# A change to a kernel

A Trainium2 kernel in raw Bass. Each change is traced through the code before it is run; then its result is given, and at the end why.

## The inputs

From the reference program:

~~~python
kernel_name = 'mk_decoder_preln_d2_seqx_r8_1fea44'
~~~

The reference program's inputs, by name, type and shape:

~~~text
x: float32 [4, 256, 256]
ctx_1024: float32 [4, 256, 128]
L0_attn_Wq: float32 [256, 256]
L0_attn_Wk: float32 [64, 256]
L0_attn_Wv: float32 [64, 256]
L0_attn_Wo: float32 [256, 256]
L0_xattn_in_proj_w: float32 [256, 128]
L0_xattn_conv_w: float32 [256, 1, 4]
L0_xattn_conv_b: float32 [256]
L0_xattn_x_proj_w: float32 [40, 256]
L0_xattn_dt_proj_w: float32 [256, 8]
L0_xattn_dt_proj_b: float32 [256]
L0_xattn_A_log: float32 [256, 16]
L0_xattn_D: float32 [256]
L0_ffn_gate_w: float32 [704, 256]
L0_ffn_up_w: float32 [704, 256]
L0_ffn_down_w: float32 [256, 704]
L0_ffn_gate_s: float32 [704]
L0_ffn_up_s: float32 [704]
L0_ffn_down_s: float32 [256]
L1_attn_w_qkv: float32 [3072, 256]
L1_attn_w_o: float32 [256, 2048]
L1_attn_qn_g: float32 [128]
L1_attn_qn_b: float32 [128]
L1_attn_kn_g: float32 [128]
L1_attn_kn_b: float32 [128]
L1_xattn_in_proj_w: float32 [256, 128]
L1_xattn_conv_w: float32 [256, 4]
L1_xattn_conv_b: float32 [256]
L1_xattn_x_proj_w: float32 [40, 256]
L1_xattn_dt_proj_w: float32 [256, 8]
L1_xattn_dt_proj_b: float32 [256]
L1_xattn_A_log: float32 [256, 16]
L1_xattn_D: float32 [256]
L1_ffn_Wr: float32 [32, 256]
L1_ffn_br: float32 [32]
L1_ffn_W1: float32 [32, 128, 256]
L1_ffn_W2: float32 [32, 256, 128]
L1_ffn_Ws1: float32 [256, 256]
L1_ffn_Ws2: float32 [256, 256]
~~~

## The kernel

This version passes the check below. Parts that the changes do not touch are left out, as marked.

~~~python
from contextlib import ExitStack
import concourse.bass as bass
import numpy as np
from concourse import mybir
F32 = mybir.dt.float32
BF16 = mybir.dt.bfloat16
F32R = mybir.dt.float32r
I32 = mybir.dt.int32
ALU = mybir.AluOpType
ACT = mybir.ActivationFunctionType
AX = mybir.AxisListType
P = 128
B, S, HID = 4, 256, 256
T = B * S
NT = T // P
HC = HID // P
DM, DI, DS, DC, DR = 128, 256, 16, 4, 8
# ... lines 18 to 40 left out
PK_DB = PK_CB + DT
# ... lines 42 to 55 left out
class Chain:
    def __init__(self, eng, sem):
        self.eng, self.sem, self.n = eng, sem, 0
    def step(self, ins):
        self.n += 1
        ins.then_inc(self.sem, 1)
        return self.n
    def wait(self, mark=None):
        self.eng.wait_ge(self.sem, self.n if mark is None else mark)
    def link(self, ins):
        self.step(ins)
        self.wait()
def build(nc, io, out):
    ctx = ExitStack()
    with ctx:
        def sb(name, shape, dt=F32):
            return ctx.enter_context(nc.sbuf_tensor(name, shape, dt))
        def sem(name):
            return ctx.enter_context(nc.semaphore(name))
        X = sb("X", [P, NT, HID])
        hidden_base = nc.sbuf_base
        H = sb("H", [P, NT, HID])
        hT = sb("hT", [P, HC, T])
        ctx_base = -(-nc.sbuf_base // 32) * 32
        ctxp = sb("ctxp", [P, B, S + DC - 1])
        pk_base = -(-nc.sbuf_base // 32) * 32
        pkb = sb("pkb", [P, PK_N])
        pk = [pkb, pkb]
        skip = sb("skip", [P, 2, DT])
        dtw = [sb(f"dtw{l}", [DR, DI]) for l in range(2)]
        LW = [pk[l][:, PK_CW:PK_CW + DC * DI].rearrange("p (k n) -> p k n", k=DC) for l in range(2)]
        scan_base = nc.sbuf_base
        DEL = sb("DEL", [P, DT, T])
        DU = sb("DU", [P, DT, T])
        ACC = sb("ACC", [P, DT, T])
        U = ACC
        dA = [sb(f"dA{s}", [P, DT, T]) for s in range(2)]
        hS = [sb(f"hS{s}", [P, DT, T]) for s in range(2)]
        BCb = [sb(f"BCb{s}", [P, 2, HALF]) for s in range(SB_LOADS)]
        def ring(tiles, g):
            k = g % RING
            flat = tiles[k // 2][:].rearrange("p d t -> p (d t)")
            return flat[:, DT * HALF * (k % 2):DT * HALF * (k % 2) + DT * HALF].rearrange("p (d t) -> p d t", d=DT)
        def qring(tiles, q):
            k = q % (HRING if tiles is hS else DRING)
            flat = tiles[k // 4][:].rearrange("p d t -> p (d t)")
            return flat[:, DT * S * (k % 4):DT * S * (k % 4) + DT * S].rearrange("p (d t) -> p d t", d=DT)
        def qbc(q):
            k = q % BRING
            flat = BCb[k // 2][:].rearrange("p r t -> p (r t)")
            return flat[:, 2 * S * (k % 2):2 * S * (k % 2) + 2 * S].rearrange("p (r t) -> p r t", r=2)
        batch = lambda b: slice(S * b, S * b + S)
        pair = lambda pr: slice(HALF * pr, HALF * pr + HALF)
        prep = lambda k: (k // 2, k % 2)
        def split(name, place, shape):
            return nc.alloc_sbuf_tensor_at(name, shape, F32R, offset=scan_base + place * DT * T * 4)
        def part(name, shape, offset):
            return nc.alloc_sbuf_tensor_at(name, shape, F32R, offset=offset)
        w1_homes = [pk_base, scan_base + 4 * DT * T * 6 + 4096, scan_base + 4 * DT * T * 4,
                    scan_base + 4 * DT * T * 4 + 4096, scan_base + 4 * DT * T * 7 + 4096 * 3, ctx_base]
        W1h = [part(f"W1h{n}", [P, HC, 512], w1_homes[n]) for n in range(6)]
        H1h = [part(f"H1h{hf}", [P, HC, HALF], hidden_base + 4096 * hf) for hf in range(2)]
        H1l = part("H1l", [P, HC, T], hidden_base + 4 * NT * HID)
        hTh, hTl = split("hTh", 0, [P, HC, T]), split("hTl", 1, [P, HC, T])
        MHh, MHl = split("MHh", 2, [P, 2, T]), split("MHl", 3, [P, 2, T])
        Wh, Wl = split("Wh", 4, [P, WRING, 512]), split("Wl", 5, [P, WRING, 512])
        negA = sb("negA", [P, DT * DS])
        cbh = sb("cbh", [P, DT])
        ident = sb("ident", [P, P])
        identb = sb("identb", [P, P], BF16)
        mask0 = sb("mask0", [P, W0 + P], BF16)
        mask1 = sb("mask1", [P, 3 * P], BF16)
        tabs = sb("tabs", [P, 6, 2, D1])
        lnst = sb("lnst", [P, NT, 6])
# ... lines 130 to 135 stand in the diff
        WO1 = WA[:, 0:H1 * HID].rearrange("p (h n) -> p h n", h=H1)
        fsc = sb("fsc", [P, 3, NI])
        dsc = sb("dsc", [P, HID])
        wb_base = nc.sbuf_base
        WB = sb("WB", [P, HC, NQ1 + 2 * NK1])
        WQKV0 = WB[:, 0, 0:HC * NQKV0].rearrange("p (c n) -> p c n", c=HC)
        WO0 = WB[:, 0, HC * NQKV0:HC * NQKV0 + HC * HID].rearrange("p (c n) -> p c n", c=HC)
        WE = [WB[:, 0, 512 * s:512 * s + 512] for s in range(WRING)]
        WS = [WB[:, 1, 512 * s:512 * s + 512] for s in range(2)]
        WRT = WB[:, 1, 1024:1024 + HC * E].rearrange("p (c e) -> p c e", c=HC)
        BR = WB[0:E, 1, 1024 + HC * E:1024 + HC * E + 1]
        W1l = part("W1l", [P, HC, NQ1 + 2 * NK1], wb_base)
        wmean = sb("wmean", [P, HC, H1 + KV1])
        arena = sb("arena", [P, 48 * 256])
        kb = 256
        def ar(k0, n):
            return arena[:, int(k0 * kb):int(k0 * kb) + n]
        Q0 = ar(0, NT * NQKV0).rearrange("p (t n) -> p t n", t=NT)
        RA = ar(12, NT * NQK0).rearrange("p (t n) -> p t n", t=NT)
        RB = ar(22, NT * NQK0).rearrange("p (t n) -> p t n", t=NT)
        SQ0 = ar(12, NT * NQKV0)
        K40 = ar(12, NT * KV0 * P).rearrange("p (t g n) -> p t g n", t=NT, g=KV0)
        cos0 = ar(32, 2 * NQK0).rearrange("p (h n) -> p h n", h=2)
        sin0 = ar(35, 2 * NQK0).rearrange("p (h n) -> p h n", h=2)
        qT0 = ar(32, KV0 * T).rearrange("p (g t) -> p g t", g=KV0)
        kT0 = ar(40, KV0 * T).rearrange("p (g t) -> p g t", g=KV0)
        TH0 = [ar(12 + 2.5 * i, 2 * (W0 + P)).rearrange("p (r n) -> p r n", r=2) for i in range(2)]
        PT0 = [WB[:, 1, 4 * S * i:4 * S * i + 4 * S].rearrange("p (r k q) -> p r k q", r=2, k=2) for i in range(2)]
        st0 = ar(30, 4 * NT * NQKV0 // D0).rearrange("p (i n) -> p i n", i=4)
        V0 = ar(20, NT * (2 * D0 + 1)).rearrange("p (t n) -> p t n", t=NT)
        rden0 = sb("rden0", [P, 4])
        O0 = tabs.rearrange("p a b c -> p (a b c)")[:, 0:S]
        aT0 = hT
        QK0, QKV0 = Q0[:, :, 0:NQK0], Q0.rearrange("p t (n d) -> p (t n) d", d=D0)
        nh0 = NT * NQKV0 // D0
        heads0 = lambda a: a.unsqueeze(2).broadcast_to([P, nh0, D0])
        tb0 = lambda a: a.rearrange("p (b h) n -> p b h n", h=2)
        def temps(k):
            if k == 1:
                two = lambda a: a.rearrange("p (d t) -> p d t", d=DT)
                return (two(ar(38, 1024)), two(ar(42, 1024)), two(WB[:, 0, 2048:3072]), ar(46, 512)[0:DR + 2 * DS, :])
            i = k % 2
            return (ring(hS, 2 * i), ring(hS, 2 * i + 1), ring(dA, 2 + i), ring(dA, i)[0:DR + 2 * DS, 0, :])
        WDN = ar(40, NI * HID).rearrange("p (i n) -> p i n", i=NI)
        hid0 = ar(0, NI * T).rearrange("p (i t) -> p i t", i=NI)
        fth = [ar(24 + 2 * s, 512) for s in range(2)]
        ft1 = [ar(28 + 2 * s, 512) for s in range(2)]
        rope1 = ar(32, 8 * D1).rearrange("p (i h d) -> p i h d", i=4, h=2)
        gains = ar(36, 8 * D1).rearrange("p (i d) -> p i d", i=8)
        SQ = ar(0, 1024).rearrange("p (t n) -> p t n", t=2)
        JA = [ar(4 + 8 * s, 1024).rearrange("p (t n) -> p t n", t=2) for s in range(2)]
        JB = ar(8, 1024).rearrange("p (t n) -> p t n", t=2)
        KT = [ar(16 + 4 * s, 1024).rearrange("p (h q) -> p h q", h=KV1) for s in range(2)]
        QT = [ar(24 + 4 * s, 1024).rearrange("p (h q) -> p h q", h=REP1) for s in range(2)]
        V1 = [ar(32 + 4 * s, 1024).rearrange("p (t n) -> p t n", t=2) for s in range(2)]
        P1 = [ar(40 + 1.5 * s, 384) for s in range(2)]
        PT1 = [ar(43 + 1.5 * s, 384) for s in range(2)]
        aT1 = [ar(46 + s, 256) for s in range(2)]
        jst = sb("jst", [P, 2, 3, 8])
        nm1 = sb("nm1", [P, 2, 2])
        sum1 = sb("sum1", [P, 2, 2])
        rc1 = sb("rc1", [P, 2, 2])
        job_bank = lambda j: 2 if j == 1 else 0
# ... lines 199 to 232 left out
        names = """act_chain dve_chain pool_chain init lw_ready conv_mm conv_tanh u_half u_ready xdbl_mm xdbl_copied bc_stored0 bc_stored1
            dtpre_mm sp_abs sp_max sp_exp sp_one sp_ln delta_ready du_ready skip_ready da_cols_zero da_ready dbu_ready scan_done c_ready acc_mm y_out
            ln_mv ln_rstd ln_h ln_tr_mm ln_tr_act ln_tr_dve qkv0_mm qkv0_copied rope0_cos rope0_sin rope0_add rope0_mean rope0_rot rope0_sq rope0_rs rope0_done v0_ready k4_ready tr0_mm tr0_copied
            s0_mm s0_tanh s0_exp pv0_mm pv0_copied pv0_tr at0_den at0_ready a_tr_mm a_tr_act a_tr_dve o0_mm x_new fsc_ready gate_tanh gate_h gate_mm gate_t nega_exp nega_ready pt0_fill
# ... lines 237 to 247 left out
        TR_LNS = [0, 2, 3, 5]
# ... lines 249 to 255 left out
        def _(sp):
            sp.dma_start(ctxp[:], io["ctxp"]).then_inc(ld["ctx"], 16)
            sp.dma_start(pk[0][:], io["pk0"]).then_inc(ld["pk0"], 16)
            sp.dma_start(X[:], xr).then_inc(ld["x"], 16)
# ... lines 260 to 274 left out
                sp.dma_start(BCb[g % SB_LOADS][:].rearrange("p r t -> p (r t)"), src).then_inc(ld_bc[g % SB_LOADS], 16)
            def load_bq(q):
                b, n = q // DS, q % DS
                sp.wait_ge(s[f"bc_stored{b // 2}"], 32)
                sp.wait_ge(s["c_ready"], LAYER_STEPS + max(q - BRING + 1, 0))
                src = bcq_dram[b, n].rearrange("r t -> (r t)").partition_broadcast(P)
                sp.dma_start(qbc(q).rearrange("p r t -> p (r t)"), src).then_inc(ld_bq[q % BRING], 16)
            sp.dma_start(WO0, io["wo0"]).then_inc(ld["wo0"], 16)
            for g in range(SB_LOADS):
                load_bc(g)
            for g in range(SB_LOADS, 8):
                load_bc(g)
            sp.wait_ge(s["delta_ready"], 2)
            sp.wait_ge(s["sp_exp"], 2)
            sp.wait_ge(s["nega_exp"], 1)
            sp.dma_start(pk[1][:], io["pk1"]).then_inc(ld["pk1"], 16)
            sp.dma_start(dtw[1][:], io["dtw1"]).then_inc(ld["pk1"], 16)
            sp.dma_start(WA[:, 0:HC * 2 * INTER], io["ffn"]).then_inc(ld["ffn"], 16)
            sp.dma_start(fsc[:, 0:2, :], io["fsc"]).then_inc(ld["ffn"], 16)
            sp.dma_start(dsc[:], io["dsc"]).then_inc(ld["ffn"], 16)
            for g in range(8, LAYER_STEPS):
                load_bc(g)
            sp.wait_ge(s["o0_mm"], 2)
            sp.dma_start(WDN, io["wdn"]).then_inc(ld["wdn"], 16)
            sp.dma_start(rope1, io["rope1"]).then_inc(ld["rope1"], 16)
            sp.dma_start(gains, io["gains"]).then_inc(ld["rope1"], 16)
            sp.dma_start(WB[:], io["wqkv1"]).then_inc(ld["wqkv1"], 16)
            for q in range(QSTEPS):
                load_bq(q)
            sp.wait_ge(s["job_mm"], len(JOB))
            sp.wait_ge(s["v_mm"], B)
            for i in range(2):
                sp.dma_start(WS[i], io["we"][E + i]).then_inc(ld["shared"], 16)
            sp.dma_start(WRT, io["wrt"]).then_inc(ld["route"], 16)
            sp.dma_start(BR, io["br"]).then_inc(ld["route"], 16)
            for e in range(WRING):
                sp.dma_start(WE[e], io["we"][e]).then_inc(ld_we[e], 16)
            sp.wait_ge(s["gate_stored"], 16)
            for e in range(WRING):
                sp.dma_start(GB[e], gate_dram[e].partition_broadcast(P)).then_inc(ld_gb[e], 16)
            with sp.Fori(1, E // WRING, 1) as i:
                for k in range(WRING):
                    sp.wait_ge(s["m_lo"], WRING * i + (k - WRING + 3))
                    sp.dma_start(WE[k], io["we"][bass.ds(WRING * i + k, 1)].rearrange("a p n -> (a p) n")).then_inc(ld_we[k], 16)
                    sp.dma_start(GB[k], gate_dram[bass.ds(WRING * i + k, 1)].rearrange("a t -> (a t)").partition_broadcast(P)).then_inc(ld_gb[k], 16)
            for hf in range(2):
                sp.wait_ge(s["x_new"], XN_GATE1 + 1 + hf)
                sp.dma_start(outr[:, 4 * hf:4 * hf + 4, :], X[:, 4 * hf:4 * hf + 4, :]).then_inc(s["out_done"], 16)
            sp.wait_ge(s["out_done"], 32)
        W1_V, W1_K = 5, 4
        W1_ORDER = [W1_V, W1_K, 0, 1, 2, 3]
        @block.gpsimd
        def _(pool):
            gp = nc.gpsimd
            ch = Chain(pool, s["pool_chain"])
            gp.memset(mhalf[:], -0.5).then_inc(s["init"], 1)
            floor = float(np.exp(np.float32(-SOFTCAP)))
            for i in range(2):
                gp.memset(PT0[i][:, :, 0, W0:S], floor).then_inc(s["pt0_fill"], 1)
                gp.memset(PT0[i][:, :, 1, 0:P], floor).then_inc(s["pt0_fill"], 1)
            pool.wait_ge(s["init"], 1)
            def ln_rstd(L, halves=(0, 1)):
                for hf in halves:
# ... lines 338 to 344 stand in the diff
                    pool.wait_ge(s["dbu_ready"], LAYER_STEPS + q + 2)
                pool.wait_ge(ld_bq[q % BRING], bq_count(q))
                h = qring(hS, q)
                gp.tensor_tensor(h, h, qbc(q)[:, 1:2, :].broadcast_to([P, DT, S]), ALU.mult).then_inc(s["c_ready"], 1)
            def zero_cols(l, slot):
                k = 3 if l else 0
                if slot == 0:
                    for pr in range(2 if l else 1):
                        pool.wait_ge(s[f"bc_stored{pr}"], 16 * (l + 1))
                    pool.wait_ge(s["dtpre_mm"], k + 1)
                else:
                    pool.wait_ge(s["delta_ready"], k + 1)
                gp.memset(dA[slot][:].rearrange("p d (b s) -> p (d b) s", b=B)[:, :, 0:1], 0.0).then_inc(s["da_cols_zero"], 1)
            ln_rstd(0)
            zero_cols(0, 0)
            zero_cols(0, 1)
            def times_c(g):
                pool.wait_ge(s["scan_done"], g + 1)
                pool.wait_ge(s["dbu_ready"], g + 2)
                pool.wait_ge(ld_bc[g % SB_LOADS], 16 * (g // SB_LOADS + 1))
                h = ring(hS, g)
                gp.tensor_tensor(h, h, BCb[g % SB_LOADS][:, 1:2, :].broadcast_to([P, DT, HALF]), ALU.mult).then_inc(s["c_ready"], 1)
            for g in POOL_STEPS:
                if g == 6:
                    pool.wait_ge(s["rope0_done"], 1)
                    gp.memset(V0[:, :, D0:D0 + 1], 1.0).then_inc(s["pt0_fill"], 1)
                times_c(g)
            ln_rstd(1)
            ln_rstd(2)
            pool.wait_ge(ld["wdn"], 16)
            pool.wait_ge(ld["ffn"], 48)
            for i in range(NI):
                m = mlen(i)
                gp.tensor_tensor(WDN[0:m, i, :], WDN[0:m, i, :], dsc[0:m, :], ALU.mult).then_inc(s["wdn_ready"], 1)
            pool.wait_ge(s["w1_mean"], 1)
            for c in range(HC):
                w = WB[:, c, 0:NQ1 + NK1].rearrange("p (h d) -> p h d", d=D1)
                gp.tensor_tensor(w, w, wmean[:, c, :].unsqueeze(2).broadcast_to([P, H1 + KV1, D1]), ALU.add).then_inc(s["w1_centered"], 1)
            def w1_low(k):
                n = W1_ORDER[k]
                pool.wait_ge(s["w1_hi"], k + 1)
                w = WB[:, :, 512 * n:512 * n + 512]
                gp.tensor_tensor(W1l[:, :, 512 * n:512 * n + 512], w, W1h[n][:].bitcast(F32), ALU.subtract).then_inc(s["w1_lo"], 1)
            zero_cols(1, 0)
            w1_low(0)
            for q in range(2):
                times_cq(q)
            w1_low(1)
            for q in range(2, 5):
                times_cq(q)
            w1_low(2)
            for q in range(5, 8):
                times_cq(q)
            ln_rstd(3, (0,))
            for q in range(8, Q_IN_FFN):
                times_cq(q)
            w1_low(3)
            w1_low(4)
            ln_rstd(3, (1,))
            w1_low(5)
            def job(j):
                pool.wait_ge(s["job_sum"], j + 1)
                st = jst[:, j % 2]
                ch.link(gp.tensor_scalar(st[:, 1, :], st[:, 0, :], 1.0 / D1, 1e-5, ALU.mult, ALU.add))
                gp.tensor_tensor(st[:, 2, :], st[:, 1, :], mhalf[:], ALU.pow).then_inc(s["job_rstd"], 1)
# ... lines 410 to 415 left out
            ln_rstd(4)
            def w_low(x, src):
                slot = x % WRING
                gp.tensor_tensor(Wl[:, slot, :], src, Wh[:, slot, :].bitcast(F32), ALU.subtract).then_inc(s["w_lo"], 1)
            def hid_low(p):
                gp.tensor_tensor(MHl[:, p, :], MH[p], MHh[:, p, :].bitcast(F32), ALU.subtract).then_inc(s["m_lo"], 1)
# ... lines 422 to 424 left out
            ln_rstd(5)
            pool.wait_ge(s["h_hi"], 2)
            z = slice(512, 1024)
            gp.tensor_tensor(hTl[:, :, z], hT[:, :, z], hTh[:, :, z].bitcast(F32), ALU.subtract).then_inc(s["h_lo_pool"], 1)
# ... lines 429 to 447 left out
        def _(act):
            sc = nc.scalar
            ch = Chain(act, s["act_chain"])
            def conv_tanh(k, d):
# ... lines 452 to 456 left out
                sc.activation(DEL[:, d, pair(pr)], ps[:, CONV_BANK[l] + 2 * pr + d, :], ACT.Tanh,
                              bias=cbh[:, d:d + 1], scale=0.5).then_inc(s["conv_tanh"], 1)
            def u_half(k, d):
# ... lines 460 to 462 left out
                sc.activation(DU[:, d, pair(pr)], ps[:, CONV_BANK[l] + 2 * pr + d, :], ACT.Identity,
                              bias=cbh[:, d:d + 1], scale=0.5).then_inc(s["u_half"], 1)
# ... lines 465 to 475 left out
            def softplus(k):
# ... lines 477 to 479 left out
                for d in range(DT):
                    sc.activation(e[:, d, :], ps[:, CONV_BANK[l] + 2 * pr + d, :], ACT.Abs,
                                  bias=pk[l][:, PK_DB + d:PK_DB + d + 1]).then_inc(s["sp_abs"], 1)
                act.wait_ge(s["sp_abs"], DT * (k + 1))
                sc.activation(e, e, ACT.Exp, scale=-1.0).then_inc(s["sp_exp"], 1)
                if k == 0:
                    return
                for d in range(DT):
                    sc.activation(DEL[:, d, pair(pr)], ps[:, CONV_BANK[l] + 2 * pr + d, :], ACT.Relu,
                                  bias=pk[l][:, PK_DB + d:PK_DB + d + 1]).then_inc(s["sp_max"], 1)
                act.wait_ge(s["sp_exp"], k + 1)
                sc.activation(one, e, ACT.Identity, bias=1.0).then_inc(s["sp_one"], 1)
            def softplus_ln(k):
                e, ln = temps(k)[0], temps(k)[2]
                act.wait_ge(s["sp_exp"], k + 1)
                sc.activation(ln, e, ACT.Ln, bias=1.0).then_inc(s["sp_ln"], 1)
# ... lines 496 to 509 left out
            def ssm_da(g, tiles=range(DT)):
# ... lines 511 to 519 left out
                for d in tiles:
                    sc.activation(bands2(ring(dA, g)[:, d, :]), bands2(DEL[:, d, pair(pr)]), ACT.Exp,
                                  scale=negA[:, d * DS + n:d * DS + n + 1]).then_inc(s["da_ready"], 1)
            def ssm_daq(q, tiles=range(DT)):
# ... lines 524 to 531 left out
                for d in tiles:
                    sc.activation(qring(dA, q)[:, d, 1:S], DEL[:, d, S * b + 1:S * b + S], ACT.Exp,
                                  scale=negA[:, d * DS + n:d * DS + n + 1]).then_inc(s["da_ready"], 1)
# ... lines 535 to 570 left out
                    ssm_da(k)
                    if k == PAIR_STEPS + RING - 1:
                        y_copy(0)
                    if k >= n:
                        break
            steps_to(0)
            d_u(0)
            steps_to(3)
            xdbl_copy(1)
            softplus(1)
            softplus_ln(1)
            for t in range(NT):
                act.wait_ge(s["qkv0_mm"], t + 1)
                sc.copy(Q0[:, t, :], ps[:, 4 + t % 4, 0:NQKV0]).then_inc(s["qkv0_copied"], 1)
            d_u(1)
            steps_to(7)
            act.wait_ge(s["rope0_rot"], 1)
            sc.activation(SQ0, Q0.rearrange("p t n -> p (t n)"), ACT.Square).then_inc(s["rope0_sq"], 1)
            steps_to(9)
            act.wait_ge(s["rope0_done"], 1)
            for g in range(KV0):
                c = H0 * D0 + D0 * g
                sc.copy(K40[:, :, g, :].rearrange("p t (r d) -> p t r d", d=D0),
                        Q0[:, :, c:c + D0].unsqueeze(2).broadcast_to([P, NT, 4, D0])).then_inc(s["k4_ready"], 1)
            for g in range(KV0):
                c = NQK0 + D0 * g
                sc.copy(V0[:, :, (D0 + 1) * g:(D0 + 1) * g + D0], Q0[:, :, c:c + D0]).then_inc(s["v0_ready"], 1)
            steps_to(10)
            for i in range(8):
                if i == 5:
                    steps_to(11)
                act.wait_ge(s["tr0_mm"], i + 1)
                g, part, hf = i // 4, (i // 2) % 2, i % 2
                dst = (qT0, kT0)[part][:, g, 512 * hf:512 * hf + 512]
                if i == 0:
                    act.wait_ge(s["bc_stored1"], 16)
                    act.wait_ge(s["delta_ready"], 2)
                sc.copy(dst, ps[:, i % 4, :]).then_inc(s["tr0_copied"], 1)
            def a_tr_copy(hf):
                act.wait_ge(s["a_tr_mm"], 2 * hf + 1)
                sc.copy(aT0[:, 0, 512 * hf:512 * hf + 512], ps[:, 2, :]).then_inc(s["a_tr_act"], 1)
            def pv0_copy(u):
                act.wait_ge(s["pv0_mm"], u + 1)
                if u:
                    act.wait_ge(s["pv0_tr"], u)
                sc.copy(O0, ps[:, 2, 0:S]).then_inc(s["pv0_copied"], 1)
            for u in range(UNITS0):
                act.wait_ge(s["s0_mm"], u + 1)
                if u >= 2:
                    act.wait_ge(s["s0_exp"], 2 * (u - 1))
                sc.activation(TH0[u % 2], ps[:, 0:2, 0:W0 + P], ACT.Tanh, scale=SCORE0).then_inc(s["s0_tanh"], 1)
                act.wait_ge(s["s0_tanh"], u + 1)
                act.wait_ge(s["pt0_fill"], 5)
                if u >= 2:
                    act.wait_ge(s["pv0_mm"], u - 1)
                pt = PT0[u % 2]
                sc.activation(pt[:, :, 0, 0:W0], TH0[u % 2][:, :, 0:W0], ACT.Exp, scale=SOFTCAP).then_inc(s["s0_exp"], 1)
                sc.activation(pt[:, :, 1, P:S], TH0[u % 2][:, :, W0:W0 + P], ACT.Exp, scale=SOFTCAP).then_inc(s["s0_exp"], 1)
                if u:
                    pv0_copy(u - 1)
                    if u - 1 == A_TR_UNIT:
                        a_tr_copy(0)
                steps_to(AT0_AT[u] + 1)
# ... lines 634 to 641 stand in the diff
            gate_tanh(0)
            y_copy(1)
            neg_a(1)
# ... lines 645 to 650 stand in the diff
            step = iter(range(Q_IN_FFN))
            for j in range(2 * NI):
                m = mlen(j // 2)
                act.wait_ge(s["f_mm"], j + 1)
                act.wait_ge(s["fsc_ready"], 1)
                if j >= 2:
                    act.wait_ge(s["f_hid"], 2 * (j - 1))
                sc.activation(fth[j % 2][0:m, :], ps[0:m, 2 * (j % 2), :], ACT.Tanh,
                              scale=fsc[0:m, 2, j // 2:j // 2 + 1]).then_inc(s["f_tanh"], 1)
                if j == PREP_XDBL:
                    xdbl_copy(2)
                    xdbl_copy(3)
                if j == PREP_DT:
                    softplus(2)
                if j == PREP_DT + 1:
                    softplus(3)
                if j == PREP_DT + 2:
                    softplus_ln(2)
                    softplus_ln(3)
                if j == PREP_DT + 5:
                    d_u(2)
                    d_u(3)
                if j in W1_AT:
                    w1_high(W1_AT.index(j))
                if j in FFN_SSM_AT:
                    ssm_daq(next(step))
                    ssm_daq(next(step))
            for q in step:
                ssm_daq(q)
                if q in W1_AFTER:
                    w1_high(len(W1_AT) + W1_AFTER.index(q))
            hidden_high(0)
            def job_sq(j):
                act.wait_ge(s["job_mm"], j + 1)
                if j >= 2:
                    act.wait_ge(s["job_sum"], j)
                k = job_bank(j)
                sc.activation(job_s(j), ps[:, k:k + 2, :], ACT.Square).then_inc(s["job_sq"], 1)
            def job_copy(b, i, x):
                j = JOB[b, i]
                dst = KT[b % 2] if i == 0 else QT[(4 * b + i - 1) % 2]
                act.wait_ge(s["job_tr_mm"], 2 * j + x + 1)
                if i == 0 and b >= 2:
                    act.wait_ge(s["s1_mm"], H1 * (b - 1))
                if i > 0 and 4 * b + i - 1 >= 2:
                    act.wait_ge(s["s1_mm"], 4 * (4 * b + i - 2))
                sc.copy(dst[:, 2 * x:2 * x + 2, :].rearrange("p a b -> p (a b)"), ps[:, job_bank(j) + x, :]).then_inc(s["job_tr_copied"], 1)
            def v_copy(b):
                act.wait_ge(s["v_mm"], b + 1)
                if b >= 2:
                    act.wait_ge(s["pv1_mm"], H1 * (b - 1))
                k = v_bank(b)
                sc.copy(V1[b % 2], ps[:, k:k + 2, :]).then_inc(s["v_copied"], 1)
            def exp1(u):
                p = u % 2
                act.wait_ge(s["s1_max"], u + 1)
                if u >= 2:
                    act.wait_ge(s["pt1_mm"], u - 1)
                sc.activation(P1[p][:, 0:P], ps[:, 2 + p, 0:P], ACT.Exp, scale=-1.0, bias=nm1[:, p, 0:1],
                              accum_out=sum1[:, p, 0:1]).then_inc(s["s1_exp"], 1)
                sc.activation(P1[p][:, P:3 * P], ps[:, 2 + p, P:3 * P], ACT.Exp, scale=-1.0, bias=nm1[:, p, 1:2],
                              accum_out=sum1[:, p, 1:2]).then_inc(s["s1_exp"], 1)
            def norm1(u):
# ... lines 714 to 774 left out
            sc.activation(rET, ps[0:E, 4:6, :].rearrange("p a b -> p (a b)"), ACT.Exp, scale=-1.0, bias=BR).then_inc(s["r_exp"], 1)
# ... lines 776 to 805 left out
        def _(dve):
# ... lines 807 to 835 left out
            def delta_round(k):
# ... lines 837 to 839 left out
                if k == 0:
                    ch.link(v.tensor_scalar(one, e, 1.0, None, ALU.add))
# ... lines 842 to 845 left out
                ch.link(v.scalar_tensor_tensor(flat(one), flat(one), -1.0, flat(e), ALU.add, ALU.subtract))
# ... lines 847 to 907 left out
            def ln_stats(L, hf):
                tiles = range(4 * hf, 4 * hf + 4)
                for t in tiles:
                    if L == 0:
                        dve.wait_ge(ld["x"], 16)
                    elif L == 4:
                        dve.wait_ge(s["x_new"], XN_FFN + t // 2 + 1)
                    else:
                        dve.wait_ge(s["x_new"], XN[L] - 1 + hf)
                    ch.step(v.bn_stats(lnst[:, t, :], X[:, t, :]))
                base = ch.n - 4
                for k, t in enumerate(tiles):
                    ch.wait(base + k + 1)
                    v.bn_aggr(lnmv[:, t, :], lnst[:, t, :]).then_inc(s["ln_mv"], 1)
            def ln_apply(L, hf):
                dve.wait_ge(s["ln_rstd"], 2 * L + hf + 1)
                for t in range(4 * hf, 4 * hf + 4):
                    v.tensor_scalar(H[:, t, :], X[:, t, :], lnmv[:, t, 0:1], lnrs[:, t:t + 1], ALU.subtract,
                                    ALU.mult).then_inc(s["ln_h"], 1)
# ... lines 927 to 938 left out
            def residual(bank0, ready, count, hf):
                dve.wait_ge(s[ready], count)
                x = X[:, 4 * hf:4 * hf + 4, :].rearrange("p t d -> p (t d)")
                v.tensor_tensor(x, x, ps[:, bank0 + 2 * hf:bank0 + 2 * hf + 2, :].rearrange("p a b -> p (a b)"),
                                ALU.add).then_inc(s["x_new"], 1)
            def fd_residual(hf):
                dve.wait_ge(s["fd_mm"], 2 * hf + 2)
                x = X[:, 4 * hf:4 * hf + 4, :].rearrange("p t d -> p (t d)")
                k = FD_BANK[hf]
                v.tensor_tensor(x, x, ps[:, k:k + 2, :].rearrange("p a b -> p (a b)"), ALU.add).then_inc(s["x_new"], 1)
            both = (0, 1)
            lw(0)
            for hf in both:
# ... lines 952 to 954 left out
            for hf in both:
                ln_apply(0, hf)
# ... lines 957 to 961 left out
            for hf in both:
# ... lines 963 to 970 left out
            delta_u(1)
            ssm_step(3)
            dve.wait_ge(s["qkv0_copied"], NT)
            dve.wait_ge(ld["rope0"], 32)
            v.tensor_tensor(tb0(RA), tb0(QK0), cos0.unsqueeze(1).broadcast_to([P, B, 2, NQK0]), ALU.mult).then_inc(s["rope0_cos"], 1)
            for hf in range(2):
                for x in range(2):
                    pick = lambda a, y: tb0(a)[:, :, hf, :].rearrange("p b (n d) -> p b n d", d=D0)[:, :, :, 16 * y:16 * y + 16]
                    sn = sin0[:, hf, :].rearrange("p (n d) -> p n d", d=D0)[:, :, 16 * x:16 * x + 16]
                    v.tensor_tensor(pick(RB, x), pick(QK0, 1 - x), sn.unsqueeze(1).broadcast_to([P, B, H0 + KV0, 16]),
                                    ALU.mult).then_inc(s["rope0_sin"], 1)
            dve.wait_ge(s["rope0_sin"], 4)
            dve.wait_ge(s["rope0_cos"], 1)
            v.tensor_tensor(QK0, RA, RB, ALU.add).then_inc(s["rope0_add"], 1)
            dve.wait_ge(s["rope0_add"], 1)
            ch.link(v.tensor_reduce(st0[:, 0, :], QKV0, AX.X, ALU.add))
            v.tensor_scalar(st0[:, 0, :], st0[:, 0, :], 1.0 / D0, None, ALU.mult).then_inc(s["rope0_mean"], 1)
            dve.wait_ge(s["rope0_mean"], 1)
            v.tensor_tensor(QKV0, QKV0, heads0(st0[:, 0, :]), ALU.subtract).then_inc(s["rope0_rot"], 1)
            for g in range(4, 6):
                ssm_step(g)
            dve.wait_ge(s["rope0_sq"], 1)
            ch.link(v.tensor_reduce(st0[:, 1, :], SQ0.rearrange("p (n d) -> p n d", d=D0), AX.X, ALU.add))
            ch.link(v.tensor_scalar(st0[:, 1, :], st0[:, 1, :], 1.0 / D0, 1e-6, ALU.mult, ALU.add))
            ch.link(v.tensor_single_scalar(st0[:, 2, :].bitcast(I32), st0[:, 1, :].bitcast(I32), 1, ALU.arith_shift_right))
            ch.link(v.tensor_scalar(st0[:, 2, :].bitcast(I32), st0[:, 2, :].bitcast(I32), -1.0, float(0x5F3759DF), ALU.mult, ALU.add))
            for k in range(3):
                ch.link(v.tensor_tensor(st0[:, 3, :], st0[:, 2, :], st0[:, 2, :], ALU.mult))
                ch.link(v.scalar_tensor_tensor(st0[:, 3, :], st0[:, 3, :], -0.5, st0[:, 1, :], ALU.mult, ALU.mult))
                last = v.scalar_tensor_tensor(st0[:, 2, :], st0[:, 3, :], 1.5, st0[:, 2, :], ALU.add, ALU.mult)
                if k < 2:
                    ch.link(last)
            last.then_inc(s["rope0_rs"], 1)
            dve.wait_ge(s["rope0_rs"], 1)
            v.tensor_tensor(QKV0, QKV0, heads0(st0[:, 2, :]), ALU.mult).then_inc(s["rope0_done"], 1)
            def at0(u):
                b, g, rp = unit0(u)
                dve.wait_ge(s["pv0_tr"], u + 1)
                if u:
                    dve.wait_ge(s["at0_ready"], u)
                o = ps[:, 3, 0:S].rearrange("p (h d) -> p h d", d=2 * D0)
                v.reciprocal(rden0[:], o[:, :, D0 - g]).then_inc(s["at0_den"], 1)
                dve.wait_ge(s["at0_den"], u + 1)
                c = P * g + 2 * D0 * rp
                v.tensor_tensor(H[:, 2 * b:2 * b + 2, c:c + 2 * D0].rearrange("p t (r d) -> p t r d", d=D0),
                                o[:, :, D0 * g:D0 * g + D0].rearrange("p (t r) d -> p t r d", t=2),
                                rden0[:].rearrange("p (t r) -> p t r", t=2).unsqueeze(3).broadcast_to([P, 2, 2, D0]),
                                ALU.mult).then_inc(s["at0_ready"], 1)
            def a_tr_copy(hf):
                dve.wait_ge(s["a_tr_mm"], 2 * hf + 2)
                v.tensor_copy(aT0[:, 1, 512 * hf:512 * hf + 512], ps[:, 3, :]).then_inc(s["a_tr_dve"], 1)
            for g in range(6, LAYER_STEPS - 4):
                ssm_step(g)
                for u in range(UNITS0):
                    if AT0_AT[u] == g:
                        at0(u)
                        if u == A_TR_UNIT:
                            a_tr_copy(0)
            lw(1)
            ssm_step(LAYER_STEPS - 4)
            a_tr_copy(1)
            ssm_step(LAYER_STEPS - 3)
            for hf in both:
# ... lines 1034 to 1041 stand in the diff
                    dve.wait_ge(s["gate_tanh"], 2 * l + hf + 1)
                    flat = H[:, 4 * hf:4 * hf + 4, :].rearrange("p a b -> p (a b)")
                    v.scalar_tensor_tensor(flat, hT[:, hf, :], 1.0, flat, ALU.add, ALU.mult).then_inc(s["gate_h"], 1)
                for hf in both:
                    dve.wait_ge(s["gate_mm"], 2 * l + hf + 1)
                    h, x = H[:, 4 * hf:4 * hf + 4, :], X[:, 4 * hf:4 * hf + 4, :]
                    if l:
                        dve.wait_ge(s["y_out"], 2 + 2 * (hf + 1))
                        for k in range(2):
                            last = v.scalar_tensor_tensor(h[:, 2 * k:2 * k + 2, :], ps[:, 2 * hf + k, :].rearrange("p (j n) -> p j n", j=2),
                                                          0.5, ACC[:, :, batch(2 * hf + k)], ALU.mult, ALU.mult)
                        last.then_inc(s["gate_t"], 1)
                    else:
                        dve.wait_ge(s["y_out"], hf + 1)
                        two = lambda a: a.rearrange("p (k j) n -> p k (j n)", k=2)
                        v.scalar_tensor_tensor(two(h), ps[:, 2 * hf:2 * hf + 2, :], 0.5, ACC[:, :, pair(hf)], ALU.mult,
                                               ALU.mult).then_inc(s["gate_t"], 1)
                    dve.wait_ge(s["gate_t"], 2 * l + hf + 1)
# ... lines 1060 to 1067 stand in the diff
                for d in range(DT):
                    u_calc(k, d)
            dve.wait_ge(ld["ffn"], 48)
            ch.link(v.tensor_scalar(fsc[:, 2, :], fsc[:, 0, :], 0.5, None, ALU.mult))
            v.tensor_tensor(fsc[:, 1, :], fsc[:, 1, :], fsc[:, 2, :], ALU.mult).then_inc(s["fsc_ready"], 1)
            def w1_means():
                dve.wait_ge(ld["wqkv1"], 16)
                for c in range(HC):
                    ch.step(v.tensor_reduce(wmean[:, c, :], WB[:, c, 0:NQ1 + NK1].rearrange("p (h d) -> p h d", d=D1), AX.X, ALU.add))
                ch.wait()
                v.tensor_scalar(wmean[:], wmean[:], -1.0 / D1, None, ALU.mult).then_inc(s["w1_mean"], 1)
            def tables():
                dve.wait_ge(ld["rope1"], 32)
                for x in range(2):
                    row = lambda i: gains[:, 4 * x + i, :].unsqueeze(1).broadcast_to([P, 2, D1])
                    cs, sn = rope1[:, 2 * x, :, :], rope1[:, 2 * x + 1, :, :]
                    t = lambda i: tabs[:, 3 * x + i, :, :]
                    ch.step(v.tensor_tensor(t(0), cs, row(0), ALU.mult))
                    ch.step(v.tensor_tensor(t(1), sn, row(2), ALU.mult))
                    ch.step(v.tensor_tensor(t(2), cs, row(1), ALU.mult))
                    ch.link(v.tensor_tensor(sn, sn, row(3), ALU.mult))
                    last = v.tensor_tensor(t(2), t(2), sn, ALU.add)
                    ch.step(last)
                ch.wait()
            step = iter(range(Q_IN_FFN))
            for j in range(2 * NI):
                m, i, hf = mlen(j // 2), j // 2, j % 2
                dve.wait_ge(s["fsc_ready"], 1)
                dve.wait_ge(s["f_tanh"], j + 1)
                v.scalar_tensor_tensor(ft1[j % 2][0:m, :], fth[j % 2][0:m, :], 1.0, ps[0:m, 2 * (j % 2), :], ALU.add,
                                       ALU.mult).then_inc(s["f_hid"], 1)
                dve.wait_ge(s["f_hid"], 2 * j + 1)
                v.scalar_tensor_tensor(hid0[0:m, i, 512 * hf:512 * hf + 512], ps[0:m, 2 * (j % 2) + 1, :], fsc[0:m, 1, i:i + 1],
                                       ft1[j % 2][0:m, :], ALU.mult, ALU.mult).then_inc(s["f_hid"], 1)
                if j == 1:
                    w1_means()
                if j == PREP_DT:
                    tables()
                if j == PREP_DT + 1:
                    delta_round(2)
                if j == PREP_DT + 2:
                    delta_round(3)
                if j == PREP_DT + 3:
                    delta_sum(2)
                    delta_u(2)
                if j == PREP_DT + 4:
                    delta_sum(3)
                    delta_u(3)
                if j in FFN_SSM_AT:
                    quarters(step, 2)
            quarters(step, 4)
            fd_residual(0)
            ln_stats(3, 0)
            quarters(step, 2)
            ln_apply(3, 0)
            hidden_parts(0)
            fd_residual(1)
            ln_stats(3, 1)
            def job(b, i):
                j, x = JOB[b, i], 0 if i else 1
                k = job_bank(j)
                pj = ps[:, k:k + 2, :].rearrange("p t (h d) -> p t h d", d=D1)
                bc = lambda a: a.unsqueeze(2).broadcast_to([P, 2, REP1, a.shape[-1]])
# ... lines 1131 to 1141 left out
            def job_sum(b, i):
# ... lines 1143 to 1146 left out
                v.tensor_reduce(jst[:, j % 2, 0, :], job_s(j).rearrange("p t (h d) -> p (t h) d", d=D1), AX.X, ALU.add).then_inc(s["job_sum"], 1)
# ... lines 1148 to 1175 left out
            for kind, a in ATT1_PLAN:
                if kind == "rot":
                    job(*a)
                elif kind == "apply1":
                    ln_apply(3, 1)
# ... lines 1181 to 1194 left out
                elif kind == "res":
                    dve.wait_ge(s["o1_mm"], H1 * (a + 1))
                    x = X[:, 2 * a:2 * a + 2, :].rearrange("p t d -> p (t d)")
                    v.tensor_tensor(x, x, ps[:, 5, :], ALU.add).then_inc(s["x_new"], 1)
            for hf in both:
# ... lines 1200 to 1202 left out
            for hf in both:
                ln_apply(4, hf)
            gate(1)
            for hf in both:
                ln_apply(5, hf)
            for hf in both:
# ... lines 1209 to 1217 left out
            ch.link(v.reciprocal(rS, rS))
# ... lines 1219 to 1223 left out
            ch.link(v.tensor_tensor(rg[3], col(2), col(3), ALU.min))
            ch.step(v.tensor_tensor(rg[4], rg[0], rg[2], ALU.max))
            ch.step(v.tensor_tensor(rg[5], rg[0], rg[2], ALU.min))
            ch.link(v.tensor_tensor(rg[1], rg[1], rg[3], ALU.max))
            ch.link(v.tensor_tensor(rg[1], rg[1], rg[5], ALU.max))
            ch.link(v.tensor_tensor(rGW[:, :, 0:G], rg[4].rearrange("p (t g) -> p t g", g=G),
# ... lines 1230 to 1233 left out
            ch.link(v.tensor_copy(rT8[:, :, 0:KG], rM8[:, :, 0:KG]))
# ... lines 1235 to 1237 left out
            ch.link(v.tensor_scalar(rGM, rGM, -2.0, None, ALU.is_equal))
            ch.link(v.tensor_tensor(rW.rearrange("p t (g e) -> p t g e", e=EPG), rS.rearrange("p t (g e) -> p t g e", e=EPG),
                                    rGM[:, :, 0:G].unsqueeze(3).broadcast_to([P, NT, G, EPG]), ALU.mult))
            ch.link(v.tensor_copy(rMS[:, :, 0:E], rW))
# ... lines 1242 to 1244 left out
            ch.link(v.tensor_copy(rE8[:, :, 0:K], rM8[:, :, 0:K]))
# ... lines 1246 to 1248 left out
            ch.link(v.tensor_scalar(rME, rME, -2.0, None, ALU.is_equal))
            ch.link(v.tensor_tensor(rW, rS, rME[:, :, 0:E], ALU.mult))
            ch.link(v.tensor_reduce(rsum[:, 0, :], rW, AX.X, ALU.add))
            ch.link(v.tensor_scalar(rsum[:, 0, :], rsum[:, 0, :], 1e-20, None, ALU.add))
            ch.link(v.reciprocal(rsum[:, 1, :], rsum[:, 0, :]))
            ch.link(v.tensor_tensor(rW, rW, rsum[:, 1, :].unsqueeze(2).broadcast_to([P, NT, E]), ALU.mult))
# ... lines 1255 to 1265 left out
            for hf in both:
                residual(4, "m_last", hf + 1, hf)
        @block.tensor
        def _(pe):
# ... lines 1270 to 1326 left out
            def ln_tr(i, halves=(0, 1)):
                L = TR_LNS[i]
                for hf in halves:
                    pe.wait_ge(s["ln_h"], NT * L + 4 * hf + 4)
                    for c in range(HC):
                        for t in range(4):
                            last = tr(ps[:, TR_BANK[i][hf] + c, P * t:P * t + P], H[:, 4 * hf + t, P * c:P * c + P], ident[:])
# ... lines 1334 to 1408 left out
            def a_tr(hf):
                pe.wait_ge(s["at0_ready"], UNITS0 if hf else A_TR_UNIT + 1)
                for c in range(HC):
                    for t in range(4):
                        last = tr(ps[:, 2 + c, P * t:P * t + P], H[:, 4 * hf + t, P * c:P * c + P], ident[:])
# ... lines 1414 to 1435 left out
            def o0(hf):
# ... lines 1437 to 1442 left out
                last.then_inc(s["o0_mm"], 1)
# ... lines 1444 to 1451 left out
            def gate_tr(l):
                for hf in range(2):
                    pe.wait_ge(s["gate_h"], 2 * l + hf + 1)
                    for j in range(4):
                        for d in range(DT):
                            c = 256 * (j % 2) + P * d
                            last = tr(ps[:, 2 * hf + j // 2, c:c + P], H[:, 4 * hf + 2 * (j // 2) + d, P * (j % 2):P * (j % 2) + P], ident[:])
# ... lines 1459 to 1778 left out
    before = {}
    for one, two in zip(claims, claims[1:]):
        before[two] = one
# ... lines 1782 to 1785 left out
def _layout(i):
# ... lines 1787 to 1795 left out
    for l in range(2):
        q = lambda n: a[f"L{l}_xattn_{n}"]
# ... lines 1798 to 1810 left out
    o["skip"] = np.stack([chan(a[f"L{l}_xattn_D"]) for l in range(2)], 1)
    sc = np.zeros((2, NI * P), f)
# ... lines 1813 to 1855 left out
~~~

## The check

Each version is built for the chip and then run in the instruction-level simulator with its race detector on. The run must end, and the outputs must be finite and agree with the reference within bounds. A version can fail by a data race, a semaphore race, a deadlock, NaN or inf, wrong values, a read of memory that it has not written, or a refusal by the build. The simulator fills memory that was never written with NaN and refuses most reads of bytes that still belong to an earlier tile.

## Change 1, to the kernel above

~~~diff
--- before.py
+++ after.py
@@ -130,6 +130,9 @@
         lnmv = sb("lnmv", [P, NT, 2])
         lnve = sb("lnve", [P, NT])
         lnrs = sb("lnrs", [P, NT])
+        lnneg = sb("lnneg", [P, NT])
+        lnoff = sb("lnoff", [P, NT])
+        ACT_LNS = (1, 2)
         mhalf = sb("mhalf", [P, NT])
         WA = sb("WA", [P, H1 * HID])
         WGU = WA[:, 0:HC * 2 * INTER].rearrange("p (c n) -> p c n", c=HC)
@@ -338,7 +341,12 @@
                     z = slice(4 * hf, 4 * hf + 4)
                     pool.wait_ge(s["ln_mv"], NT * L + 4 * hf + 4)
                     ch.link(gp.tensor_scalar(lnve[:, z], lnmv[:, z, 1], 1e-5, None, ALU.add))
-                    gp.tensor_tensor(lnrs[:, z], lnve[:, z], mhalf[:, z], ALU.pow).then_inc(s["ln_rstd"], 1)
+                    if L in ACT_LNS:
+                        ch.step(gp.tensor_scalar(lnneg[:, z], lnmv[:, z, 0], -1.0, None, ALU.mult))
+                        ch.link(gp.tensor_tensor(lnrs[:, z], lnve[:, z], mhalf[:, z], ALU.pow))
+                        gp.tensor_tensor(lnoff[:, z], lnneg[:, z], lnrs[:, z], ALU.mult).then_inc(s["ln_rstd"], 1)
+                    else:
+                        gp.tensor_tensor(lnrs[:, z], lnve[:, z], mhalf[:, z], ALU.pow).then_inc(s["ln_rstd"], 1)
             def times_cq(q):
                 pool.wait_ge(s["scan_done"], LAYER_STEPS + q + 1)
                 if q not in Q_GROUP_ENDS:
@@ -634,8 +642,15 @@
             pv0_copy(UNITS0 - 1)
             steps_to(LAYER_STEPS - 1)
             a_tr_copy(1)
+            def ln_apply(L, hf):
+                act.wait_ge(s["ln_rstd"], 2 * L + hf + 1)
+                for t in range(4 * hf, 4 * hf + 4):
+                    sc.activation(H[:, t, :], X[:, t, :], ACT.Identity, bias=lnoff[:, t:t + 1],
+                                  scale=lnrs[:, t:t + 1]).then_inc(s["ln_h"], 1)
             def gate_tanh(l):
                 for hf in range(2):
+                    if 3 * l + 1 in ACT_LNS:
+                        ln_apply(3 * l + 1, hf)
                     act.wait_ge(s["ln_h"], NT * (3 * l + 1) + 4 * hf + 4)
                     sc.activation(hT[:, hf, :], H[:, 4 * hf:4 * hf + 4, :].rearrange("p a b -> p (a b)"), ACT.Tanh,
                                   scale=0.5).then_inc(s["gate_tanh"], 1)
@@ -645,6 +660,10 @@
             for k in (2, 3):
                 for d in range(DT):
                     conv_tanh(k, d)
+                    if k == 3 and d == 0:
+                        ln_apply(2, 0)
+                if k == 3:
+                    ln_apply(2, 1)
                 for d in range(DT):
                     u_half(k, d)
             ln_tr_copy(1)
@@ -1034,8 +1053,6 @@
                 residual(0, "o0_mm", hf + 1, hf)
                 ln_stats(1, hf)
             ssm_step(LAYER_STEPS - 2)
-            for hf in both:
-                ln_apply(1, hf)
             ssm_step(LAYER_STEPS - 1)
             def gate(l):
                 for hf in both:
@@ -1060,8 +1077,6 @@
                     v.tensor_tensor(x, x, h, ALU.add).then_inc(s["x_new"], 1)
                     ln_stats(2 + 3 * l, hf)
             gate(0)
-            for hf in both:
-                ln_apply(2, hf)
             for hf in both:
                 ln_tr_copy(1, hf)
             for k in (2, 3):
~~~

### Trace

**Step 1. Hunks in order.**
- Hunk 1: new SBUF tiles `lnneg`, `lnoff`, each [P, 8] F32, placed between `lnrs` and `mhalf`; constant `ACT_LNS = (1, 2)`.
- Hunk 2 (GpSimd): for L in (1, 2), `ln_rstd` computes `lnneg`, `lnrs`, `lnoff`; the `ln_rstd` increment moves to the `lnoff` instruction.
- Hunk 3 (ScalarE): new `ln_apply(L, hf)` writes `H`, increments `ln_h`; called with L=1 inside `gate_tanh(0)`.
- Hunk 4 (ScalarE): `ln_apply(2, 0)` after `conv_tanh(3, 0)`, `ln_apply(2, 1)` after `conv_tanh(3, 1)`.
- Hunks 5 and 6 (VectorE): the calls for L=1 and L=2 are removed.

**Step 2. Space and addresses.** Each new tile is 8*4 = 32 bytes per partition, 64 in all. Later bases shift by 64, a multiple of 32, so `wb_base` keeps its alignment. `hidden_base`, `pk_base` and `scan_base` are taken earlier and do not move. The total cannot be formed, because constants such as `PK_N` are not printed.

**Step 3. GpSimd chain.** For L=1, hf=0, z = 0:4. `pool.wait_ge(s["ln_mv"], 12)`, then the linked `lnve`. `ch.step(lnneg)` makes n+1; `ch.link(lnrs ...)` makes n+2 and waits for n+2. Is `lnneg` complete before `lnoff` reads it? The wait is for the full count of all chain increments, so both must have landed; this matters because the Trainium skill's GPSIMD page says consecutive Pool instructions are no barrier. `lnoff` then carries `ln_rstd`, so a reader that sees the count sees `lnrs` too. Operands are all SBUF F32, with no PSUM involved. `mhalf` is set under `init`.

**Step 4. Reuse of the small tiles.** Does `ln_rstd(2, 0)` overwrite `lnrs[0:4]`, `lnoff` or `lnneg` while L=1 still uses them? It waits for `ln_mv` 20, which comes from `ln_stats(2, 0)` inside `gate(0)`, after `x_new`, after `gate_t`, after `gate_mm`, after `dve.wait_ge(s["gate_tanh"], 1)`. That tanh waits for `ln_h` 12, that is all four activations of (1, 0), which themselves waited for `ln_rstd` 3. Half 1 has the same chain with 4 and 16. The same chain protects `lnmv`: the removed VectorE wait on `ln_rstd` is replaced by the wait on `gate_tanh`, which lies downstream of the pool's read.

For L=3, `ln_rstd(3, (0,))` needs `ln_mv` 28, so `fd_residual(0)`, so `fd_mm` 2. The FFN matmuls take the transposed `H`, whose `ln_tr(1)` waits `NT * 2 + 4 * hf + 4` = 20 and 24. The L=2 activations have thus finished. The matmul lines themselves are left out, but the FFN's input is the L=2 normalisation.

**Step 5. Semaphore `ln_h`.** Counts now: VectorE 1..8, ScalarE 9..16 and 17..24, VectorE from 25. Can increments of different engines meet the same wait? ScalarE's first increment needs `ln_rstd` 3, hence `x_new` from `o0_mm`, hence the attention built from `ln_tr(0)`, which waited for 4 and 8. The first eight are complete by then. VectorE's L=3 increments need `ln_rstd` 7, which step 4 places after count 24. Waits 12, 16, 20, 24 can only be met by ScalarE's own groups. `gate_tanh(1)` uses L=4, not in `ACT_LNS`; VectorE still calls `ln_apply(4, hf)` and `ln_apply(5, hf)`.

**Step 6. `H` and `X` at L=1.** ScalarE writes `H[:, 0:4]`. Earlier users are `at0` (VectorE write) and `a_tr(0)` (TensorE read, both c). ScalarE's own `a_tr_copy` waits only for the c=0 count; does the c=1 transpose remain unordered? No: `ln_rstd` 3 goes back to `residual(0, "o0_mm", 1, 0)`, and that output projection contracts both chunks of `aT0`, the second copied after its `a_tr_mm`. Half 1 likewise through `o0_mm` 2. `X` is read after `x_new` and `ln_stats`; it is next written in `gate(0)` after `gate_tanh` for the same half. The VectorE gate reads `H` after `gate_tanh`, and the tanh was preceded by `act.wait_ge(s["ln_h"], 12)`, so ScalarE's write and read are separated by a semaphore rather than by queue order.

**Step 7. `H` and `X` at L=2.** (2, 0) waits for `ln_rstd` 5, after `x_new` of the gate's half 0. The last reader of `H[:, 0:4]` is `v.tensor_tensor(x, x, h, ALU.add)`, which produced that `x_new`; the transposes of `gate_tr(0)` finished before `gate_mm`. Half 1 mirrors this with 6. `fd_residual` writes `X` only after the FFN, downstream of `ln_h` 24.

**Step 8. Progress of `gate_tanh(0)`.** ScalarE has already issued `steps_to(LAYER_STEPS - 1)` and `a_tr_copy(1)`. `ln_rstd` 3 and 4 need VectorE's `ln_stats(1, hf)`, which stand before `ssm_step(LAYER_STEPS - 2)` and need no gate result. The pool reaches `ln_rstd(1)` after `POOL_STEPS`; VectorE formerly blocked on that before its last step, and now does not, so the demand there is weaker. No cycle appears.

**Step 9. Progress of `ln_apply(2, hf)`.** It needs `gate(0)` to finish: `gate_tanh` 1 and 2, `gate_mm`, `y_out` 1 and 2. `y_copy(1)` and `gate_tanh(0)` stand ahead of it on ScalarE. VectorE then goes to `ln_tr_copy(1, hf)`, which waits on TensorE, which waits for `ln_h` 20. The question is whether `conv_tanh(3, 0)`, `conv_tanh(3, 1)` or `u_half(2, d)`, ahead of the new calls, need anything behind `ln_tr(1)`. If TensorE ran `ln_tr(1)` before the convolution of k=3, ScalarE would wait for `conv_mm` while TensorE waited for `ln_h`. TensorE's order and the waits in `conv_tanh` and `u_half` are left out. Printed evidence: ScalarE drains all of k=2 and 3 before its own `ln_tr_copy(1)`, which fits convolutions issued ahead of the transposes; their inputs `ctxp` and `pk1` do not depend on L=2. VectorE's `u_calc` for k=2 follows `ln_tr_copy(1)`, so a wait of `conv_tanh(3, ·)` on it would close a cycle, but pair 0 and pair 1 occupy different halves of `DEL` and `DU`. No printed line makes a cycle.

**Step 10. Operands and arithmetic.** `activation(..., ACT.Identity, bias=lnoff[:, t:t + 1], scale=lnrs[:, t:t + 1])` computes `func(scale * in + bias)` with [P, 1] pointers, which the Trainium skill's ScalarE page allows; it gives x*r - mean*r, equal to (x - mean)*r up to F32 rounding. Input and output are SBUF F32 of [P, 256]. `lnoff` columns 0:4 and 4:8 are both written before their reads.

**Step 11. Weighing.** No race, semaphore ambiguity, unwritten read or wrong formula was found. The riskiest new access is ScalarE's write of `H` for L=2, closed by `act.wait_ge(s["ln_rstd"], 2 * L + hf + 1)` through `x_new`. What remains is a possible deadlock from TensorE's unseen order around `ln_tr(1)`, and a small chance of a full SBUF. The forecast is a pass.

Verdict before the run: it passes the check (chance of passing: 83 in 100).

### Result

The version failed with a data race.

~~~text
RaceCondition: Single-core race (core 0)
WRITE(hT) without proper synchronization with prior op READ(hT) which is PE instruction #545, but this WRITE is only synchronized with PE instructions through #544.
Prior Instruction I-6087 :  PE Matmult wait:S[a_tr_dve]>=2 out=[dt.float32@ps_set+1024:[[4096, 128], [1, 256]]] in=[dt.float32@WB_set+768:[[6144, 128], [1, 256]], dt.float32@hT_set+512:[[2048, 128], [1, 128]]] start_tensor_calc=True stop_tensor_calc=False tile_size=(128, 128) tile_position=(0, 0) 
Current Instruction I-1437 : ACT Activation wait:S[ln_h]>=12 out=[dt.float32@hT_set:[[2048, 128], [1, 1024]]] in=[dt.float32@H_set:[[2048, 128], [1, 1024]], 0, 0.5, 0] func=ActivationFunctionType.Tanh  update:S[gate_tanh]++1
~~~

## Trying a fix

`I-1437` is `gate_tanh(0)`, half 0: after `ln_h` 12 it writes `hT[:, 0, :]`, all 1024 columns. `I-6087`, waiting for `a_tr_dve` 2, reads `hT` from 512, so it is an output-projection matmul of half 1; PE #545 is the missing read, #544 the covered one. Formerly VectorE raised `ln_h` 12 after both residuals, hence `o0_mm` 2. The added ScalarE `ln_apply(1, 0)` needs `ln_rstd` 3, hence only `ln_stats(1, 0)` and `o0_mm` 1. The repair must restore `o0_mm` 2 before that tanh. The same slip at L=2 lets `ln_h` 20 precede VectorE's half 1 gate read of banks 2 and 3, where `ln_tr(1)` could likely collide; `gate_t` 2 closes it. One wait in the shared `ln_apply` serves both.

~~~diff
--- before.py
+++ after.py
@@ -644,4 +644,5 @@
             a_tr_copy(1)
             def ln_apply(L, hf):
+                act.wait_ge(s["o0_mm" if L == 1 else "gate_t"], 2)
                 act.wait_ge(s["ln_rstd"], 2 * L + hf + 1)
                 for t in range(4 * hf, 4 * hf + 4):
~~~

`o0_mm` 2 orders every matmul that reads `aT0` before ScalarE overwrites `hT`. It needs `a_tr_copy(1)` on both engines, already issued there, so no cycle is added. `gate_t` 2 needs both tanh halves and `y_copy(1)`, all earlier on ScalarE. Neither wait changes a count or takes space. The remaining risk is another ordering, hidden in left-out TensorE or convolution lines, that formerly rested on VectorE raising `ln_h`; a pass is likelier. Chance of passing: 80 in 100.

The patched version passed the check.

The run confirms that `o0_mm` 2 cures the reported race and that neither wait deadlocks; the patched version was not run on a chip. The `gate_t` wait rests on left-out bank choices, was not tested alone and may be needless order: normalising half 0 at L=2 gives up its overlap with half 1 of `gate(0)` up to `gate_t` 2. The `o0_mm` wait also holds back the `H` writes, though only the tanh needs it.

## Why change 1 failed

The deciding rule, that engines run in parallel and only semaphores order shared memory, is stated on the Trainium skill's architecture page. Before the change the guard was VectorE's program order: `ln_apply(1, hf)` stood after the loop that ran `residual(0, "o0_mm", hf + 1, hf)` for both halves. No printed line on ScalarE waited for `o0_mm` itself. The hazard is real on a chip; whether its timing would expose it was not run.

The trace in hindsight. Step 6 stopped short. What it says of `H` and `X` holds, but it used `o0_mm` only to protect `H`, as in "Half 1 likewise through `o0_mm` 2". No step asked what the tanh itself overwrites. The trace, which names `aT0` in step 6, never followed it to `hT`.

The printed lines show the conflict: `aT0 = hT`, the copy to `aT0[:, 0, 512 * hf:512 * hf + 512]`, and the write to `hT[:, hf, :]`. In the projection hf selects a column range; in the tanh it selects a chunk. Steps 4 and 5 traced the same `ln_rstd` 3 chain without asking this.

Step 9's deadlock worry did not come true: the patched version keeps those calls in place and ends. Its claim that `ln_apply(2, hf)` needs `gate(0)` to finish is false for half 0 of the version as run: `ln_rstd` 5 follows the `ln_stats` of half 0 alone, as step 7 has it. Step 11 named the wrong riskiest access, and its forecast of a pass rested on a search for races that had left out `hT`.

To carry over. When a producer moves to another engine and its half-by-half semaphore no longer follows a loop over both halves, recheck every later access that relied on that semaphore, aliases included, such as `aT0 = hT`. Compare the exact columns that each half index selects in reader and writer.
